# A change to a kernel

A Trainium2 kernel in raw Bass. Each change is traced through the code before it is run; then its result is given, and at the end why.

## The inputs

From the reference program:

~~~python
kernel_name = 'mk_seq_preln_d2_jaxref_r8_2b0eb3'
~~~

The reference program's inputs, by name, type and shape:

~~~text
L0_attn_x: float32 [4, 1024, 128]
L0_attn_ln1_g: float32 [128]
L0_attn_ln1_b: float32 [128]
L0_attn_Wq: float32 [128, 1024]
L0_attn_bq: float32 [1024]
L0_attn_Wk: float32 [128, 1024]
L0_attn_bk: float32 [1024]
L0_attn_Wv: float32 [128, 1024]
L0_attn_bv: float32 [1024]
L0_attn_Wg: float32 [128, 1024]
L0_attn_bg: float32 [1024]
L0_attn_decay_logit: float32 [16]
L0_attn_Wo: float32 [1024, 128]
L0_attn_bo: float32 [128]
L0_attn_ln2_g: float32 [128]
L0_attn_ln2_b: float32 [128]
L0_attn_W1: float32 [128, 512]
L0_attn_b1: float32 [512]
L0_attn_W2: float32 [512, 128]
L0_attn_b2: float32 [128]
L0_ffn_Wg: float32 [128, 16]
L0_ffn_bg: float32 [16]
L0_ffn_bias: float32 [16]
L0_ffn_W1: float32 [16, 128, 256]
L0_ffn_b1: float32 [16, 256]
L0_ffn_W2: float32 [16, 256, 128]
L0_ffn_b2: float32 [16, 128]
L1_attn_Wq: float32 [128, 128]
L1_attn_bq: float32 [128]
L1_attn_Wk: float32 [128, 128]
L1_attn_bk: float32 [128]
L1_attn_Wv: float32 [128, 128]
L1_attn_bv: float32 [128]
L1_attn_Wo: float32 [128, 128]
L1_attn_bo: float32 [128]
L1_ffn_Wq: float32 [128, 128]
L1_ffn_bq: float32 [128]
L1_ffn_Wk: float32 [128, 128]
L1_ffn_bk: float32 [128]
L1_ffn_Wv: float32 [128, 128]
L1_ffn_bv: float32 [128]
L1_ffn_Wo: float32 [128, 128]
L1_ffn_bo: float32 [128]
L1_ffn_Wg: float32 [128, 8]
L1_ffn_bg: float32 [8]
L1_ffn_W1: float32 [8, 128, 512]
L1_ffn_b1: float32 [8, 512]
L1_ffn_W2: float32 [8, 512, 128]
L1_ffn_b2: float32 [8, 128]
L1_ffn_g1: float32 [128]
L1_ffn_be1: float32 [128]
L1_ffn_g2: float32 [128]
L1_ffn_be2: float32 [128]
~~~

## The kernel

This version passes the check below. Parts that the changes do not touch are left out, as marked.

~~~python
import numpy as np
import concourse.bass as bass
from concourse import mybir
from contextlib import ExitStack, contextmanager
F32 = mybir.dt.float32
F32R = mybir.dt.float32r
U32 = mybir.dt.uint32
ALU = mybir.AluOpType
ACT = mybir.ActivationFunctionType
AX = mybir.AxisListType
B, L, D = 4, 1024, 128
P = 128
NT = L // P
HALF = 512
NH = L // HALF
TPH = HALF // P
CH = 16 * 64 // P
FF = 512 // P
HEADS, DH = 16, 8
# ... lines 20 to 28 stand in the diff
                ("ln2_g", 1), ("ln2_b", 1), ("b1", FF),
                ("att0_bq", 1), ("att0_bk", 1), ("att0_bqr", 1), ("att0_bkr", 1),
                ("att1_bq", 1), ("att1_bk", 1), ("att1_bqr", 1), ("att1_bkr", 1)):
# ... lines 32 to 36 left out
GATES = {name: i for i, name in enumerate(("moe0_bg", "moe0_bias", "moe1_bg"))}
FIRST_LOADS = 12
INV = 8
PLACES = 8
# ... lines 41 to 47 stand in the diff
@contextmanager
def stage(nc, *names):
    with ExitStack() as ctx:
        sems = [ctx.enter_context(nc.semaphore(n)) for n in names]
# ... lines 52 to 54 left out
        first = 0
        for n in range(1, len(numbers) + 1):
            if n == len(numbers) or numbers[n] != numbers[n - 1] + 1:
                nc.gpsimd.sem_clear(range(numbers[first], numbers[n - 1] + 1))
                first = n
# ... lines 60 to 62 left out
    def link(ins):
        done[0] += 1
        ins.then_inc(sem, 1)
        eng.wait_ge(sem, done[0])
    return link
NORM = ("step", "var_ready", "std_ready", "tile_ready", "turned", "y_copied")
def norm_vector(dve, t, sems, src, dst, twice=None, row_gain=None, row_shift=None):
    step, var_ready, std_ready, tile_ready = sems[:4]
    link = chain(dve, step)
    ways = 1 if twice is None else 2
    var, std, rstd, tmp = (t[k][:, 0:ways, :] for k in ("var", "std", "rstd", "tmp"))
    for i in range(NT):
        last = dve.bn_stats(t["stats"][:, i, :], src[:, i, :])
    link(last)
    for i in range(NT):
        last = dve.bn_aggr(t["mv"][:, i, :], t["stats"][:, i, :])
    link(last)
    last = dve.tensor_scalar(t["var"][:, 0, :], t["mv"][:, :, 1], EPS, None, ALU.add)
    if twice is not None:
        last = dve.tensor_scalar(t["var"][:, 1, :], t["mv"][:, :, 1], 1 + EPS, EPS * EPS, ALU.mult, ALU.add)
# ... lines 83 to 89 left out
    for way, to in ((1, twice), (0, dst)):
# ... lines 91 to 101 left out
def norm_scalar_root(act, t, sems, ways=1):
    act.wait_ge(sems[1], 1)
    act.activation(t["std"][:, 0:ways, :], t["var"][:, 0:ways, :], ACT.Sqrt).then_inc(sems[2], 1)
def norm_scalar_copy(act, t, sems, dst_t, gain=None, shift=None, bank0=0):
    turned, y_copied = sems[4:6]
# ... lines 107 to 113 left out
def norm_tensor(pe, t, sems, dst, bank0=0):
# ... lines 115 to 129 left out
    with stage(nc, *NORM, "high", "w_high") as (block, *sems, high, w_high):
        @block.sync
        def _(sp):
            sp.wait_ge(t["first_loaded"], 16 * (FIRST_LOADS - 4))
        @block.vector
        def _(dve):
            norm_vector(dve, t, sems, t["x"](), t["xn"], twice=t["yn"])
            for i in range(4):
                dve.wait_ge(w_high, i + 1)
                dve.tensor_tensor(w.low[:, i, :], t["ffh"][:, i, :], w.high[:, i, :].bitcast(F32),
                                  ALU.subtract)
            take_low_inputs(dve, t, high)
        @block.scalar
        def _(act):
            norm_scalar_root(act, t, sems, 2)
            act.wait_ge(t["weights_loaded"], 16 * 4)
            for i in range(4):
                act.activation(w.high[:, i, :], t["ffh"][:, i, :], ACT.Copy).then_inc(w_high, 1)
            norm_scalar_copy(act, t, sems, t["y_f"], t["col"]("ln1_g"), t["col"]("ln1_b"))
            split_inputs(act, t, sems, high)
        @block.tensor
        def _(pe):
            norm_tensor(pe, t, sems, t["yn"])
def recurrence(nc, t, w):
    units = [(c, h) for c in range(CH) for h in range(NH)]
    NB, LAG, BANKS = 3, 2, 6
    psum, col = t["psum"], t["col"]
# ... lines 157 to 199 left out
            norm_scalar_copy(act, t, sems, t["y_t"], col("ln2_g"), col("ln2_b"))
# ... lines 201 to 228 left out
        def _(pool):
            pool.tensor_tensor(t["x2"][:, :, :], t["xn"][:, :, :], t["row"]("bo"), ALU.add).then_inc(x_added, 1)
            for u in range(len(units)):
                pool.wait_ge(scanned, u + 1)
                pool.wait_ge(dve_used, 2 * u + 2)
                if u >= NB:
                    pool.wait_ge(out_done, u - NB + 1)
                pool.tensor_tensor(t["gated"][:, u % NB, :], t["state"][:, u % 2, :], t["qg"][:, u % 2, :],
                                   ALU.mult).then_inc(gated, 1)
def feed_forward(nc, t, w):
    psum, col = t["psum"], t["col"]
# ... lines 240 to 258 left out
        def _(act):
            norm_scalar_root(act, t, sems, 2)
            for n in range(FF * NH):
                f, h = n // NH, n % NH
                act.wait_ge(hidden, n + 1)
                act.activation(t["ffh"][:, f, h * HALF:(h + 1) * HALF], psum[:, n % 4, :], ACT.Gelu,
                               bias=col("b1", f)).then_inc(gelued, 1)
            norm_scalar_copy(act, t, sems, t["y_f"], t["col"]("ln1_g"), t["col"]("ln1_b"), 4)
            split_inputs(act, t, sems, high)
        @block.gpsimd
        def _(pool):
            link = chain(pool, x_step)
            link(pool.tensor_tensor(t["x"](), t["x"](), t["x2"][:, :, :], ALU.add))
            link(pool.tensor_tensor(t["x"](), t["x"](), t["row"]("b2"), ALU.add))
        @block.vector
        def _(dve):
            norm_vector(dve, t, sems, t["x_next"](), t["xn"], twice=t["yn"])
            take_low_inputs(dve, t, high)
            dve.wait_ge(x_step, 2)
            for h in range(NH):
                dve.wait_ge(out_done, TPH * (h + 1))
                s = slice(h * TPH, (h + 1) * TPH)
                dve.tensor_tensor(t["x"](h * TPH, TPH), psum[:, 6 + h, :].rearrange("p (a d) -> p a d", d=D),
                                  t["x"](h * TPH, TPH), ALU.add)
def pick_two(dve, link, t, layer, E, to_exp, exped):
    lg, mx, ix, sel, wt, tmp = (t[k] for k in ("lg", "mx8", "ix8", "sel", "wt", "tmp2"))
# ... lines 285 to 293 left out
        last = dve.max(mx[:, i, :], lg[:, i, :])
    link(last)
    for i in range(B * NT):
        last = dve.max_index(ix[:, i, :], mx[:, i, :], lg[:, i, :])
# ... lines 298 to 309 left out
def route(nc, t, layer, E, tiles):
    psum, T, TE = t["psum"], B * NT, B * NT * E
    lg, sel, oh0, oh1, both, pos, cnt, upto = (t[k] for k in ("lg", "sel", "oh0", "oh1", "both", "pos", "cnt", "upto"))
# ... lines 313 to 315 left out
    with stage(nc, "step", "to_exp", "exped", "both_ready", "counted") as \
            (block, step, to_exp, exped, both_ready, counted):
        @block.scalar
        def _(act):
            act.wait_ge(to_exp, 1)
            if layer:
                act.activation(lg[:, :, :], lg[:, :, :], ACT.Exp).then_inc(exped, 1)
            else:
                act.activation(t["tmp2"][:, :, 1], t["tmp2"][:, :, 0], ACT.Exp).then_inc(exped, 1)
        @block.tensor
        def _(pe):
            pe.wait_ge(both_ready, 1)
            both_flat = both[:, :, :].rearrange("p t e -> p (t e)")
            pe.matmul(psum[:, 0, 0:TE], t["before"][:, :], both_flat, start=True, stop=True)
            pe.matmul(psum[:, 1, 0:TE], t["ones"][:, :], both_flat, start=True, stop=True).then_inc(counted, 1)
        @block.vector
        def _(dve):
# ... lines 333 to 355 left out
            dve.tensor_reduce(sel[:, :, 0], oh0[:, :, :], AX.X, ALU.add)
            link(dve.tensor_reduce(sel[:, :, 1], oh1[:, :, :], AX.X, ALU.add))
            row = [1, tiles, E]
            link(dve.tensor_tensor(t["ended"][:, 0:tiles, :], iota[0:1, 0:tiles].unsqueeze(2).to_broadcast(row),
# ... lines 360 to 365 stand in the diff
    link(dve.tensor_scalar(x, x, -float(3 * 2 ** 22), None, ALU.add))
def invert(nc, t, tiles):
    psum, T = t["psum"], B * NT
    sel, hi, lo, G = t["sel"], t["hi"], t["lo"], INV
    pairs = 2 * T
    flat = lambda a: a[:, :, :].rearrange("p t k -> p (t k)")
    with stage(nc, "step", "lo_ready", "hi_ready", "used") as (block, step, lo_ready, hi_ready, used):
        @block.vector
        def _(dve):
# ... lines 375 to 378 left out
            for c in range(pairs // G):
                if c >= 2:
                    dve.wait_ge(used, G * (c - 1))
                dve.tensor_tensor(t["lo_hot"][:, c % 2, :, :], t["iota"][:, 0:P].unsqueeze(1).to_broadcast([P, G, P]),
                                  flat(lo)[:, c * G:(c + 1) * G].unsqueeze(2).to_broadcast([P, G, P]),
# ... lines 384 to 402 stand in the diff
                if n % G == 0:
                    pe.wait_ge(lo_ready, n // G + 1)
                pe.wait_ge(hi_ready, n + 1)
# ... lines 406 to 447 stand in the diff
            def up(i):
                pe.wait_ge(x_ready, i + 1)
                pe.wait_ge(staged, i + 1)
                if i >= 2:
                    pe.wait_ge(activated, F * (i - 1))
                for f in range(F):
                    last = pe.matmul(psum[:, 2 + i % 2, f * P:(f + 1) * P],
                                     t["stage"][:, i % NST, W1 + f * P:W1 + (f + 1) * P], t["x_t"][:, i % 2, :],
                                     start=True, stop=True)
                last.then_inc(hidden, 1)
            def down(i):
                pe.wait_ge(activated, F * (i + 1))
                if i >= 2:
                    pe.wait_ge(y_ready, i - 1)
                for f in range(F):
                    last = pe.matmul(psum[:, 4 + i % 2, 0:P], t["hid"][:, i % 2, f, :],
# ... lines 464 to 479 stand in the diff
                for f in range(F):
                    act.activation(t["hid"][:, i % 2, f, :], psum[:, 2 + i % 2, f * P:(f + 1) * P], func,
                                   bias=t["stage"][:, i % NST, B1 + f:B1 + f + 1]).then_inc(activated, 1)
        @block.vector
        def _(dve):
            def x_copy(i):
                dve.wait_ge(turned, i + 1)
                if i >= 2:
                    dve.wait_ge(hidden, i - 1)
                dve.tensor_copy(t["x_t"][:, i % 2, :], psum[:, i % 2, 0:P]).then_inc(x_ready, 1)
# ... lines 490 to 524 stand in the diff
    with stage(nc, *NORM, "done", "logit_step", "stored") as (block, *sems, done, logit_step, stored):
        @block.sync
        def _(sp):
            sp.wait_ge(sems[3], NT)
            sp.dma_start(t["n_rows"][bass.ds(b * L, L), :].rearrange("(i p) d -> p i d", p=P),
                         t["xn"][:, :, :]).then_inc(stored, 16)
            sp.wait_ge(stored, 16)
        if layer == 1:
            @block.gpsimd
            def _(pool):
                pool.wait_ge(sems[3], NT)
                pool.tensor_copy(t["n_view"](), t["xn"][:, :, :])
        @block.scalar
        def _(act):
            norm_scalar_root(act, t, sems)
            norm_scalar_copy(act, t, sems, t["y_t"])
        @block.tensor
        def _(pe):
            norm_tensor(pe, t, sems, t["xn"])
            for i in range(NT):
                pe.wait_ge(sems[5], i // TPH + 1)
                last = pe.matmul(t["psum"][:, 2, i * E:(i + 1) * E], t["y_t"][:, i * P:(i + 1) * P],
                                 w.gate[layer][:, 0:E], start=True, stop=True)
            last.then_inc(done, 1)
        @block.vector
        def _(dve):
            norm_vector(dve, t, sems, src, t["xn"], row_gain=row_gain, row_shift=row_shift)
            v = t["lg"][:, bass.ds(b * NT, NT), :]
            dve.wait_ge(done, 1)
            dve.tensor_tensor(v, t["psum"][:, 2, 0:NT * E].rearrange("p (t e) -> p t e", e=E),
                              t["grow"](f"moe{layer}_bg", E), ALU.add).then_inc(logit_step, 1)
            if layer == 0:
                dve.wait_ge(logit_step, 1)
# ... lines 558 to 573 stand in the diff
        @block.vector
        def _(dve):
            combine(dve, t, b, copied, mixed, lambda i, n: xn[:, i:i + n, :], t["n_view"])
            norm_vector(dve, t, sems, xn, x2, row_gain=t["row"]("g2"), row_shift=t["row"]("be2"))
            dve.wait_ge(sems[3], NT)
            for h in range(NH):
                dve.tensor_tensor(x(h * TPH, TPH), x(h * TPH, TPH), x2[:, h * TPH:(h + 1) * TPH, :],
                                  ALU.add).then_inc(added, 1)
def attention_inputs(nc, t, w, layer, a, b):
# ... lines 583 to 604 stand in the diff
            for n, (k, h) in enumerate(jobs):
                if n >= 2:
                    pe.wait_ge(rot_used, n - 1)
                pe.wait_ge(sems[5], h + 1)
                for i, m in enumerate(((wq, wqr), (wk, wkr))[k]):
                    pe.matmul(psum[:, 2 * (n % 2) + i, :], m, t["y_t"][:, h * HALF:(h + 1) * HALF],
                              start=True, stop=True).then_inc(proj_done, 1)
            for i in range(NT):
                last = pe.matmul(psum[:, 4 + i // TPH, (i % TPH) * P:(i % TPH + 1) * P], t["y_t"][:, i * P:(i + 1) * P],
# ... lines 614 to 617 left out
        def _(dve):
# ... lines 619 to 621 left out
            for n, (k, h) in enumerate(jobs):
# ... lines 623 to 628 left out
                dve.scalar_tensor_tensor(a["ra"][:, n % 2, :], psum[:, 2 * (n % 2), :], col(f"att{layer}_b{name}"),
                                         t["cos"][:, s], ALU.add, ALU.mult).then_inc(rot_a, 1)
                dve.wait_ge(proj_done, 2 * n + 2)
                dve.scalar_tensor_tensor(a["rb"][:, n % 2, :], psum[:, 2 * (n % 2) + 1, :],
                                         col(f"att{layer}_b{name}r"), t["sin"][:, s],
                                         ALU.add, ALU.mult).then_inc(rot_used, 1)
                dve.wait_ge(rot_a, n + 1)
                dve.wait_ge(rot_used, n + 1)
                dve.tensor_tensor(a["rot"][:, n % 2, :], a["ra"][:, n % 2, :], a["rb"][:, n % 2, :],
                                  ALU.add).then_inc(summed, 1)
# ... lines 639 to 645 stand in the diff
        def _(pool):
            def take_low(n):
                k, h = jobs[n]
                s = slice(h * HALF, (h + 1) * HALF)
                hi, lo = ((a["qh"], a["ql"]), (a["kh"], a["kl"]))[k]
                pool.wait_ge(high, n + 1)
                if before:
# ... lines 653 to 663 stand in the diff
            norm_scalar_copy(act, t, sems, t["y_t"], bank0=6)
            for n, (k, h) in enumerate(jobs):
                s = slice(h * HALF, (h + 1) * HALF)
                act.wait_ge(summed, n + 1)
                if before:
                    act.wait_ge(stored, before)
                act.activation((a["qh"], a["kh"])[k][:, s], a["rot"][:, n % 2, :], ACT.Copy).then_inc(high, 1)
UN = GH * NT
NKF = 4
NP = 3 * GH
S_BANK, NS = 0, 3
M_BANK, NM = 3, 2
# ... lines 676 to 681 stand in the diff
    first = [("max", *divmod(u, UN)) for u in range(LEAD)]
    first.insert(UN, ("turn_max", 0, 0))
    for u in range(LEAD, GROUPS * UN):
# ... lines 685 to 696 left out
def attention(nc, t, w, layer, a):
    psum = t["psum"]
    first, plan = fill_plan()
    fills = first + [f for at in plan for f in at]
    number = {f: n for n, f in enumerate(fills)}
    by_act = [f[0] == "turn_o" for f in fills]
    nsteps = GROUPS * STEPS
    heads = ((2, 0), (3, 1))
    units = [j for _ in range(NT) for step in range(2) for j in heads[step]]
    def place(u):
        return u // GH, units[u]
    with stage(nc, "loaded0", "loaded1", "loaded2", "loaded3", "row0", "row1", "cleared", "filled", "used", "turned",
               "scored", "exped", "weighed", "out_copied", "recip", "o_copied") as \
            (block, loaded0, loaded1, loaded2, loaded3, row0, row1, cleared, filled, used, turned,
             scored, exped, weighed, out_copied, recip, o_copied):
        loaded, row = (loaded0, loaded1, loaded2, loaded3), (row0, row1)
# ... lines 713 to 738 stand in the diff
                store_maxima(g)
                if g + 3 < GROUPS:
                    load(g + 3)
        @block.tensor
        def _(pe):
# ... lines 744 to 752 left out
            def fill(f, parts=(0, 1)):
# ... lines 754 to 761 left out
                if kind == "max":
                    i, j = place(u)
# ... lines 764 to 772 stand in the diff
                    done = number["max", g, UN - 1] + 1
                    pe.wait_ge(used, done - sum(by_act[:done]))
                    pe.transpose(psum[0:UN, bank, 0:P], a["mx"][:, g % 2, :], t["ident"][:, :]).then_inc(filled, 1)
                elif kind == "turn_out":
                    pe.wait_ge(out_copied, NH * g + u + 1)
                    for i in range(TPH):
                        last = pe.transpose(psum[:, bank, i * P:(i + 1) * P], a["o_raw"][:, u, i * P:(i + 1) * P],
                                            t["ident"][:, :])
                    last.then_inc(filled, 1)
                elif kind == "turn_o":
                    done = number["turn_out", NG * g + NG - 1, u] + 1
                    pe.wait_ge(used, done - sum(by_act[:done]))
                    for i in range(TPH):
                        last = pe.transpose(psum[:, bank, i * P:(i + 1) * P], a["o"][:, u * TPH + i, :], t["ident"][:, :])
                    last.then_inc(filled, 1)
                else:
                    pe.wait_ge(o_copied, NH * g + u + 1)
                    for i in range(TPH):
                        c = (u * TPH + i) * P
                        last = pe.matmul(psum[:, bank, i * P:(i + 1) * P], t["y_t"][:, c:c + P], w.att[layer][5],
                                         start=True, stop=True)
                    last.then_inc(filled, 1)
            def score(s, j):
                g, (h, i) = s // STEPS, divmod(s % STEPS, NT)
                n = GH * s + j
                if s % STEPS == 0 and j == 0:
# ... lines 799 to 806 stand in the diff
                b, h0 = g // NG, (g % NG) * GH
                pe.wait_ge(exped, GH * (s + 1))
# ... lines 809 to 819 stand in the diff
                two = todo.pop(0) if todo and todo[0][0] == "max" else None
                score(s, 0)
# ... lines 822 to 841 left out
        def _(act):
# ... lines 843 to 864 left out
                    copy_o(s // (NG * STEPS) - 1)
            copy_out(GROUPS - 1, NH - 1)
# ... lines 867 to 874 stand in the diff
                    continue
                dve.wait_ge(filled, n + 1)
                if kind == "max":
                    i, j = place(u)
                    c = NT * j + i
                    dve.tensor_reduce(a["mx"][:, g % 2, c:c + 1], psum[:, bank:bank + 2, :].rearrange("p a d -> p (a d)"),
                                      AX.X, ALU.max).then_inc(used, 1)
# ... lines 882 to 902 left out
def build(nc, x_in, cols_in, rows_in, gates_in, ident_in, cos_in, sin_in, w0_in, wo_in, w1_in, w2_in,
          att_in, gate_in, consts_in, moe0_in, moe1_in, out):
    with ExitStack() as ctx:
        names = {}
        def sb(name, shape, dt=F32, where=ctx):
            names[name] = names.get(name, 0) + 1
            return where.enter_context(nc.sbuf_tensor(f"{name}_{names[name]}", shape, dt))
        t = {}
        t["psum"] = ctx.enter_context(nc.psum_tensor("psum", [P, 8, HALF], F32))
# ... lines 912 to 914 left out
        t["y_t"] = sb("y_t", [P, L])
# ... lines 916 to 918 left out
        t["parts"] = nc.dram_tensor("qk_parts", [B, 2, HEADS, ROWS_QK, L], F32).ap()
# ... lines 920 to 930 left out
        att = sb("att", [P, 2, 6, P])
        w.att = [[att[:, i, k, :] for k in range(6)] for i in range(2)]
        gate_w = sb("gate_w", [P, 2, 16])
# ... lines 934 to 944 stand in the diff
        with stage(nc, "loaded") as (block, loaded):
            @block.sync
            def _(sp):
                for to, of in ((x_all[:, 0:NT, :], x_v[:, 0:NT, :]), (cols[:, :], cols_in), (t["ident"][:, :], ident_in)):
                    sp.dma_start(to, of).then_inc(loaded, 16)
                sp.wait_ge(loaded, 48)
            @block.scalar
            def _(act):
                act.wait_ge(loaded, 48)
                lo, hi = COLS["decay"]
                act.activation(t["decay"][:, :], cols[:, lo:hi], ACT.Sigmoid)
# ... lines 956 to 962 left out
        with ExitStack() as scope:
# ... lines 964 to 976 left out
            for n, (to, of) in enumerate(loads):
                nc.sync.dma_start(to, of).then_inc(t["weights_loaded" if n < 4 else "first_loaded"], 16)
            load_experts(0)
            t["x"] = view(x_all, 0)
            recurrence_start(nc, t, w)
            with nc.Fori(0, B) as b:
# ... lines 983 to 990 stand in the diff
                    t[name] = sb(name, [P, T, E], where=scope)
                for name in ("cnt", "upto", "over"):
                    t[name] = sb(name, [P, E, T], where=scope)
# ... lines 994 to 998 left out
                t["mx8"], t["ix8"] = sb("mx8", [P, T, 8], where=scope), sb("ix8", [P, T, 8], U32, where=scope)
                t["sel"], t["tmp2"] = sb("sel", [P, T, 2], where=scope), sb("tmp2", [P, T, 2], where=scope)
                t["ended"], t["who"] = sb("ended", [1, tiles, E], where=scope), sb("who", [1, tiles], where=scope)
                t["expert_of"] = sb("expert_of", [1, tiles], U32, where=scope)
# ... lines 1003 to 1014 stand in the diff
                nc.sync.dma_start(consts[:, :], consts_in).then_inc(t["moe_loaded"], 16)
                with nc.Fori(0, B) as b:
                    t["x"], t["n_view"] = view(x_all, b), view(n_all, b)
                    prepare(b)
                for eng in (nc.vector, nc.tensor, nc.gpsimd):
# ... lines 1020 to 1044 stand in the diff
                    for name in ("qh", "ql", "kh", "kl"):
# ... lines 1046 to 1067 stand in the diff
                a["mx"] = sb("mx", [P, 2, UN], where=scope)
                a["m_row"] = sb("m_row", [UN, 2, P], F32R, where=scope)
                a["rs"] = sb("rs", [P, 2, TPH, GH], where=scope)
                a["sum"] = [view(target, b) for b in range(B)]
# ... lines 1072 to 1083 stand in the diff
def layout(i):
    def cols(a):
        return np.reshape(a, (-1, P)).T
# ... lines 1087 to 1112 left out
    att = []
    for wq, wk, wv, wo in ((i["L1_attn_Wq"].T, i["L1_attn_Wk"].T, i["L1_attn_Wv"].T, i["L1_attn_Wo"].T),
                           (i["L1_ffn_Wq"], i["L1_ffn_Wk"], i["L1_ffn_Wv"], i["L1_ffn_Wo"])):
        att.append(np.stack([wq, wk, swap(wq), swap(wk), wv, wo], 1))
    gate_w = np.zeros((P, 2, 16), np.float32)
    gate_w[:, 0, :], gate_w[:, 1, 0:8] = i["L0_ffn_Wg"], i["L1_ffn_Wg"]
    consts = np.zeros((P, NCONSTS), np.float32)
# ... lines 1120 to 1128 stand in the diff
        e = w1.shape[0]
        return np.concatenate([
            w1.transpose(1, 0, 2), np.reshape(np.reshape(w2, (e, -1, P, D)).transpose(2, 0, 1, 3), (P, e, -1)),
# ... lines 1132 to 1152 left out
~~~

## The check

Each version is built for the chip and then run in the instruction-level simulator with its race detector on. The run must end, and the outputs must be finite and agree with the reference within bounds. A version can fail by a data race, a semaphore race, a deadlock, NaN or inf, wrong values, a read of memory that it has not written, or a refusal by the build. The simulator fills memory that was never written with NaN and refuses most reads of bytes that still belong to an earlier tile. The race detector takes semaphore waits and drains, with what follows from them, as order. Queue order serves between TensorE's matmuls and transposes, except in the row-tile case below; on another engine it does not order a compute instruction's write after an earlier compute instruction's read, whatever the distance. It also counts as data races, when nothing orders them, two engines on one PSUM bank and 32-partition quadrant, reads included; two matmuls from different row tiles of one tiling mode into one bank and quadrant; and two Pool instructions in which different Q7 cores both read or both write the same 16 partitions, the cores being counted from each operand's start partition. A wait on an engine's compute instruction covers its earlier compute instructions. Most reads of SBUF or PSUM bytes last written under another tensor's name are refused, padding included.

## Change 1, to the kernel above

~~~diff
--- before.py
+++ after.py
@@ -20,9 +20,12 @@
 GH = 4
 NG = HEADS // GH
 GR = GH * DH
-VW = DH + 1
-ROWS_QK = 3 * DH
+VE = DH + 1
+VW = 32
+ROWS_QK = 3 * DH + 1
 PART_STORES = 6
+KT = 32
+KM = KT // GR
 EPS = 1e-5
 COLS, at = {}, 0
 for name, n in (("ln1_g", 1), ("ln1_b", 1), ("bq", CH), ("bk", CH), ("bv", CH), ("bg", CH), ("decay", CH),
@@ -41,7 +44,7 @@
 SLOT_TILES = 80
 CONSTS, at = {}, 0
 for name, n in (("iota", P), ("iota128", B * NT), ("keep", 16 * B * NT), ("before", P), ("ones", P),
-                ("place", 2 * B * NT), ("unfilled", SLOT_TILES)):
+                ("token", B * NT)):
     CONSTS[name] = (at, at + n)
     at += n
 NCONSTS = at
@@ -360,6 +363,7 @@
                                    end[0:1, 0:E].unsqueeze(1).to_broadcast(row), ALU.is_ge))
             link(dve.tensor_reduce(t["who"][:, 0:tiles], t["ended"][:, 0:tiles, :], AX.X, ALU.add))
             dve.tensor_scalar(t["expert_of"][:, 0:tiles], t["who"][:, 0:tiles], float(E - 1), None, ALU.min)
+            dve.tensor_copy(t["slot_of"][:, :, :], sel[:, :, :])
 def floor(dve, link, x, lowest):
     link(dve.tensor_scalar(x, x, -lowest, None, ALU.add))
     link(dve.tensor_scalar(x, x, float(3 * 2 ** 22), None, ALU.add))
@@ -384,19 +388,11 @@
                                   ALU.is_equal).then_inc(lo_ready, 1)
                 for n in range(c * G, (c + 1) * G):
                     dve.tensor_scalar(t["hi_hot"][:, n % (2 * G), 0:tiles], t["iota"][:, 0:tiles],
-                                      flat(hi)[:, n:n + 1], t["place"][:, n:n + 1],
+                                      flat(hi)[:, n:n + 1], t["token"][:, n // 2:n // 2 + 1],
                                       ALU.is_equal, ALU.mult).then_inc(hi_ready, 1)
             dve.wait_ge(used, pairs)
-            v, place, token = psum[:, 2, 0:tiles], t["place_f"][:, 0:tiles], t["token_f"][:, 0:tiles]
-            link(dve.tensor_scalar(token, v, -1.0, 0.0, ALU.add, ALU.max))
-            link(dve.tensor_scalar(token, token, 0.5, None, ALU.mult))
-            floor(dve, link, token, 0.25)
-            link(dve.tensor_scalar(place, v, 0.0, None, ALU.is_equal))
-            link(dve.tensor_tensor(place, place, t["unfilled"][:, 0:tiles], ALU.mult))
-            link(dve.tensor_tensor(place, place, v, ALU.add))
-            link(dve.tensor_scalar(place, place, -1.0, None, ALU.add))
-            dve.tensor_copy(t["token_of"][:, 0:tiles], token)
-            dve.tensor_copy(t["place_of"][:, 0:tiles], place)
+            link(dve.tensor_scalar(t["token_f"][:, 0:tiles], psum[:, 2, 0:tiles], -1.0, 0.0, ALU.add, ALU.max))
+            dve.tensor_copy(t["token_of"][:, 0:tiles], t["token_f"][:, 0:tiles])
         @block.tensor
         def _(pe):
             for n in range(pairs):
@@ -406,42 +402,35 @@
                 last = pe.matmul(psum[:, 2, 0:tiles], t["lo_hot"][:, (n // G) % 2, n % G, :],
                                  t["hi_hot"][:, n % (2 * G), 0:tiles], start=(n == 0), stop=(n == pairs - 1))
                 last.then_inc(used, 1)
-def expert_tiles(nc, t, it, KT, F, func):
+def expert_tiles(nc, t, tiles, F, func):
     psum, W1, W2, B1 = t["psum"], 0, F * P, 2 * F * P
     B2 = B1 + F
     NX, NST = PLACES, 3
-    with stage(nc, "indices", "staged", "turned", "x_ready", "hidden", "activated", "y_done", "y_ready") as \
-            (block, indices, staged, turned, x_ready, hidden, activated, y_done, y_ready):
-        def moved(sems, counts, i):
-            n = i % NX
-            turns = len(range(n, KT, NX))
-            return sems[n], it * (16 * turns) + (counts[n] + 16 * (i // NX + 1))
+    with stage(nc, "staged", "turned", "x_ready", "hidden", "activated", "y_done", "y_ready",
+               *(f"stored{i}" for i in range(NX))) as \
+            (block, staged, turned, x_ready, hidden, activated, y_done, y_ready, *stored):
+        gathered, gathers = t["gathered"], list(t["gathers"])
+        for i in range(NX):
+            t["gathers"][i] += 16 * len(range(i, tiles, NX))
         @block.gpsimd
         def _(pool):
-            pool.tensor_copy(t["token_now"][:, 0:KT], t["token_of"][:, bass.ds(it * KT, KT)]).then_inc(indices, 1)
-            pool.tensor_copy(t["place_now"][:, 0:KT], t["place_of"][:, bass.ds(it * KT, KT)]).then_inc(indices, 1)
-            pool.wait_ge(indices, 2)
-            def gather(i):
+            for i in range(tiles):
                 if i >= NX:
                     pool.wait_ge(turned, i - NX + 1)
                 pool.indirect_dma_start(t["x_in"][:, i % NX, :], None, t["n_rows"],
-                                        bass.IndirectOffsetOnAxis(ap=t["token_now"][:, i:i + 1], axis=0))\
-                    .then_inc(t["gathered"][i % NX], 16)
-            for i in range(NX - 1):
-                gather(i)
-            for i in range(KT):
-                if i + NX - 1 < KT:
-                    gather(i + NX - 1)
-                pool.wait_ge(y_ready, i + 1)
-                pool.indirect_dma_start(t["answers"],
-                                        bass.IndirectOffsetOnAxis(ap=t["place_now"][:, i:i + 1], axis=0),
-                                        t["y_out"][:, i % NX, :], None).then_inc(t["scattered"][i % NX], 16)
-            for i in range(KT - NX, KT):
-                pool.wait_ge(*moved(t["scattered"], t["scatters"], i))
+                                        bass.IndirectOffsetOnAxis(ap=t["token_of"][:, i:i + 1], axis=0))\
+                    .then_inc(gathered[i % NX], 16)
+        @block.sync
+        def _(sp):
+            for i in range(tiles):
+                sp.wait_ge(y_ready, i + 1)
+                sp.dma_start(t["answers"][i * P:(i + 1) * P, :], t["y_out"][:, i % NX, :]).then_inc(stored[i % NX], 16)
+            for i in range(tiles - NX, tiles):
+                sp.wait_ge(stored[i % NX], 16 * (i // NX + 1))
         @block.tensor
         def _(pe):
             def turn(i):
-                pe.wait_ge(*moved(t["gathered"], t["gathers"], i))
+                pe.wait_ge(gathered[i % NX], gathers[i % NX] + 16 * (i // NX + 1))
                 if i >= 2:
                     pe.wait_ge(x_ready, i - 1)
                 pe.transpose(psum[:, i % 2, 0:P], t["x_in"][:, i % NX, :], t["ident"][:, :]).then_inc(turned, 1)
@@ -464,16 +453,16 @@
                                      t["stage"][:, i % NST, W2 + f * P:W2 + (f + 1) * P],
                                      start=(f == 0), stop=(f == F - 1))
                 last.then_inc(y_done, 1)
-            for i in range(KT + 2):
-                if i < KT:
+            for i in range(tiles + 2):
+                if i < tiles:
                     turn(i)
-                if 1 <= i <= KT:
+                if 1 <= i <= tiles:
                     up(i - 1)
                 if i >= 2:
                     down(i - 2)
         @block.scalar
         def _(act):
-            for i in range(KT):
+            for i in range(tiles):
                 act.wait_ge(hidden, i + 1)
                 if i >= 2:
                     act.wait_ge(y_done, i - 1)
@@ -490,35 +479,39 @@
             def y_copy(i):
                 dve.wait_ge(y_done, i + 1)
                 if i >= NX:
-                    dve.wait_ge(*moved(t["scattered"], t["scatters"], i - NX))
+                    dve.wait_ge(stored[i % NX], 16 * (i // NX))
                 dve.tensor_tensor(t["y_out"][:, i % NX, :], psum[:, 4 + i % 2, 0:P],
                                   t["stage"][:, i % NST, B2:B2 + P], ALU.add).then_inc(y_ready, 1)
             def stage_weights(i):
-                e = dve.value_load(t["expert_of"][0:1, bass.ds(it * KT + i, 1)], min_val=0, max_val=t["E"] - 1)
+                e = dve.value_load(t["expert_of"][0:1, i:i + 1], min_val=0, max_val=t["E"] - 1)
                 if i >= NST:
                     dve.wait_ge(y_ready, i - NST + 1)
                 dve.tensor_copy(t["stage"][:, i % NST, :], t["ew"][:, bass.ds(e, 1), :]
                                 .rearrange("p a c -> p (a c)")).then_inc(staged, 1)
             stage_weights(0)
-            for i in range(KT + 2):
-                if i < KT:
+            for i in range(tiles + 2):
+                if i < tiles:
                     x_copy(i)
                 if i >= 2:
                     y_copy(i - 2)
-                if i + 1 < KT:
+                if i + 1 < tiles:
                     stage_weights(i + 1)
-def fetch(sp, t, b, sem):
-    sp.dma_start(t["back"][:, :, :, :], t["answers"][bass.ds(b * (2 * L), 2 * L), :]
-                 .rearrange("(i p k) d -> p i k d", p=P, k=2)).then_inc(sem, 16)
+def fetch(pool, t, b):
+    for i in range(NT):
+        for k in range(2):
+            pool.indirect_dma_start(t["back"][:, b % 2, i, k, :], None, t["answers"],
+                                    bass.IndirectOffsetOnAxis(ap=t["slot_of"][:, b * NT + i, k:k + 1], axis=0))\
+                .then_inc(t["fetched"], 16)
+            t["fetches"] += 16
 def combine(dve, t, b, copied, mixed, out, base):
     dve.tensor_copy(t["w_now"][:, :, :], t["wt"][:, bass.ds(b * NT, NT), :]).then_inc(copied, 1)
     dve.wait_ge(copied, 1)
     for i in range(NT):
-        dve.scalar_tensor_tensor(t["mixed"][:, i, :], t["back"][:, i, 0, :], t["w_now"][:, i, 0:1],
+        dve.scalar_tensor_tensor(t["mixed"][:, i, :], t["back"][:, b % 2, i, 0, :], t["w_now"][:, i, 0:1],
                                  base(i, 1).rearrange("p a d -> p (a d)"), ALU.mult, ALU.add).then_inc(mixed, 1)
     for i in range(NT):
         dve.wait_ge(mixed, i + 1)
-        dve.scalar_tensor_tensor(out(i, 1).rearrange("p a d -> p (a d)"), t["back"][:, i, 1, :],
+        dve.scalar_tensor_tensor(out(i, 1).rearrange("p a d -> p (a d)"), t["back"][:, b % 2, i, 1, :],
                                  t["w_now"][:, i, 1:2], t["mixed"][:, i, :], ALU.mult, ALU.add).then_inc(mixed, 1)
     dve.wait_ge(mixed, 2 * NT)
 def gate_logits(nc, t, w, layer, b, E, src, row_gain=None, row_shift=None):
@@ -558,16 +551,18 @@
                 dve.tensor_tensor(v, v, t["grow"]("moe0_bias", E), ALU.add)
 def finish(nc, t, b):
     xn, x2, x = t["xn"], t["x2"], t["x"]
-    with stage(nc, *NORM, "copied", "mixed", "fetched", "added") as (block, *sems, copied, mixed, fetched, added):
+    with stage(nc, *NORM, "copied", "mixed", "added") as (block, *sems, copied, mixed, added):
         @block.sync
         def _(sp):
-            sp.wait_ge(mixed, 2 * NT)
-            fetch(sp, t, (b + 1) % B, fetched)
             for h in range(NH):
                 sp.wait_ge(added, h + 1)
-                sp.dma_start(t["out_v"][bass.ds(b, 1), :, h * TPH:(h + 1) * TPH, :], x(h * TPH, TPH))\
+                sp.dma_start(t["out_v"][b, :, h * TPH:(h + 1) * TPH, :], x(h * TPH, TPH))\
                     .then_inc(t["out_stored"], 16)
-            sp.wait_ge(fetched, 16)
+        @block.gpsimd
+        def _(pool):
+            if b + 1 < B:
+                fetch(pool, t, b + 1)
+                pool.wait_ge(t["fetched"], t["fetches"])
         @block.scalar
         def _(act):
             norm_scalar_root(act, t, sems)
@@ -583,22 +578,16 @@
     psum, col = t["psum"], t["col"]
     wq, wk, wqr, wkr, wv, wo = w.att[layer]
     jobs = [(k, h) for k in range(2) for h in range(NH)]
-    with stage(nc, *NORM, "proj_done", "rot_used", "summed", "high", "low", "v_done", "rot_a", "fetched",
-               "copied", "mixed") as \
-            (block, *sems, proj_done, rot_used, summed, high, low, v_done, rot_a, fetched, copied, mixed):
+    with stage(nc, *NORM, "proj_done", "rot_used", "summed", "high", "low", "v_done", "rot_a", "copied", "mixed") as \
+            (block, *sems, proj_done, rot_used, summed, high, low, v_done, rot_a, copied, mixed):
         stored, before = t["parts_stored"], PART_STORES * 16 * (B * layer + b)
         @block.sync
         def _(sp):
-            if layer == 0:
-                sp.wait_ge(mixed, 2 * NT)
-                fetch(sp, t, (b + 1) % B, fetched)
             for k, (first, second, third) in enumerate((("qh", "qh", "ql"), ("kh", "kl", "kh"))):
                 for i, part in enumerate((first, second, third)):
                     sp.wait_ge(low if part in ("ql", "kl") else high, NH * (k + 1))
                     sp.dma_start(t["parts"][b, k, :, i * DH:(i + 1) * DH, :],
                                  a[part][:, :].bitcast(F32)).then_inc(stored, 16)
-            if layer == 0:
-                sp.wait_ge(fetched, 16)
         @block.tensor
         def _(pe):
             norm_tensor(pe, t, sems, t["xn"], 6)
@@ -639,7 +628,8 @@
             for h in range(NH):
                 dve.wait_ge(v_done, h + 1)
                 bias = t["rows"][:, ROWS[f"att{layer}_bv"]:ROWS[f"att{layer}_bv"] + 1, :].to_broadcast([P, TPH, D])
-                dve.tensor_tensor(t["v_ext"][:, b * NT + h * TPH:b * NT + (h + 1) * TPH, :, 0:DH],
+                dve.tensor_tensor(t["v_ext"][:, b * NT + h * TPH:b * NT + (h + 1) * TPH, 0:HEADS * VE]
+                                  .rearrange("p i (h c) -> p i h c", c=VE)[:, :, :, 0:DH],
                                   psum[:, 4 + h, :].rearrange("p (i h d) -> p i h d", i=TPH, d=DH),
                                   bias.rearrange("p i (h d) -> p i h d", d=DH), ALU.add)
         @block.gpsimd
@@ -653,11 +643,15 @@
                     pool.wait_ge(stored, before)
                 pool.tensor_tensor(lo[:, s], a["rot"][:, n % 2, :], hi[:, s].bitcast(F32),
                                   ALU.subtract).then_inc(low, 1)
+            if layer == 0 and b + 1 < B:
+                fetch(pool, t, b + 1)
             pool.wait_ge(sems[3], NT)
             pool.tensor_tensor(t["sum"](), (t["x"]() if layer == 0 else t["xn"][:, :, :]),
                                t["row"](f"att{layer}_bo"), ALU.add)
             for n in range(len(jobs)):
                 take_low(n)
+            if layer == 0 and b + 1 < B:
+                pool.wait_ge(t["fetched"], t["fetches"])
         @block.scalar
         def _(act):
             norm_scalar_root(act, t, sems)
@@ -676,6 +670,7 @@
 O_BANK = 7
 STEPS = NH * NT
 LEAD = 40
+WARM = 8
 GROUPS = B * NG
 def fill_plan():
     plan = [[] for _ in range(GROUPS * STEPS + 8)]
@@ -713,26 +708,29 @@
         PIECES = 2 * GH
         @block.gpsimd
         def _(pool):
-            pool.wait_ge(t["parts_stored"], PART_STORES * 16 * B * (layer + 1))
-            pool.memset(a["ks"][:, :, :].bitcast(F32), -1.0).then_inc(cleared, 1)
+            for n in range(NKF):
+                pool.memset(a["qs"][:, n, :].bitcast(F32), 0.0).then_inc(cleared, 1)
+                pool.memset(a["ks"][:, n, :, :].bitcast(F32), 0.0).then_inc(cleared, 1)
         @block.sync
         def _(sp):
             def load(g):
                 if g >= NKF:
                     sp.wait_ge(scored, GH * STEPS * (g - NKF + 1))
+                else:
+                    sp.wait_ge(cleared, 2 * (g + 1))
                 b, h0, n = g // NG, (g % NG) * GH, g % NKF
-                for k, to in enumerate((a["qs"], a["ks"])):
-                    for j in range(GH):
-                        sp.dma_start(to[GR * j:GR * j + ROWS_QK, n, :].bitcast(F32), t["parts"][b, k, h0 + j, :, :])\
-                            .then_inc(loaded[n], 16)
+                for j in range(GH):
+                    r = slice(GR * j, GR * j + ROWS_QK)
+                    sp.dma_start(a["qs"][r, n, :].bitcast(F32), t["parts"][b, 0, h0 + j, :, :]).then_inc(loaded[n], 16)
+                    sp.dma_start(a["ks"][r, n, j % KM, :].bitcast(F32), t["parts"][b, 1, h0 + j, :, :])\
+                        .then_inc(loaded[n], 16)
             def store_maxima(g):
                 sp.wait_ge(turned, g + 1)
                 for j in range(GH):
-                    r = GR * j + ROWS_QK
+                    r = GR * j + ROWS_QK - 1
                     sp.dma_start(a["qs"][r:r + 1, g % NKF, :].bitcast(F32).rearrange("r (i c) -> r i c", c=P),
                                  a["m_row"][NT * j:NT * (j + 1), g % 2, :].bitcast(F32)).then_inc(row[g % 2], 16)
             sp.wait_ge(t["parts_stored"], PART_STORES * 16 * B * (layer + 1))
-            sp.wait_ge(cleared, 1)
             for g in range(3):
                 load(g)
             for g in range(GROUPS):
@@ -764,9 +762,9 @@
                     if u == 0 and parts[0] == 0:
                         pe.wait_ge(loaded[g % NKF], 16 * 2 * GH * (g // NKF + 1))
                     for h in parts:
-                        r = slice(GR * j, GR * j + ROWS_QK)
+                        r = slice(j // KM * KT, (j // KM + 1) * KT)
                         last = pe.matmul(psum[:, bank + h, :], a["qs"][r, g % NKF, i * P:(i + 1) * P],
-                                         a["ks"][r, g % NKF, h * HALF:(h + 1) * HALF], start=True, stop=True)
+                                         a["ks"][r, g % NKF, j % KM, h * HALF:(h + 1) * HALF], start=True, stop=True)
                     if parts[-1] == 1:
                         last.then_inc(filled, 1)
                 elif kind == "turn_max":
@@ -799,8 +797,8 @@
                     pe.wait_ge(row[g % 2], 16 * GH * (g // 2 + 1))
                 if n >= NS:
                     pe.wait_ge(exped, n - NS + 1)
-                r = slice(GR * j, GR * j + ROWS_QK + 1)
-                pe.matmul(psum[:, S_BANK + n % NS, :], a["ks"][r, g % NKF, i * P:(i + 1) * P],
+                r = slice(j // KM * KT, (j // KM + 1) * KT)
+                pe.matmul(psum[:, S_BANK + n % NS, :], a["ks"][r, g % NKF, j % KM, i * P:(i + 1) * P],
                           a["qs"][r, g % NKF, h * HALF:(h + 1) * HALF], start=True, stop=True).then_inc(scored, 1)
             def weigh(s):
                 g, (h, i) = s // STEPS, divmod(s % STEPS, NT)
@@ -809,11 +807,13 @@
                 if i == 0 and (g or h):
                     pe.wait_ge(out_copied, NH * g + h)
                 for j in range(GH):
-                    last = pe.matmul(psum[GR * j:GR * j + VW, O_BANK, :], t["v_ext"][:, b * NT + i, h0 + j, :],
+                    last = pe.matmul(psum[GR * j:GR * j + VW, O_BANK, :], t["v_ext"][:, b * NT + i, VE * (h0 + j):VE * (h0 + j) + VW],
                                      a["p"][:, (GH * s + j) % NP, :], start=(i == 0), stop=(i == NT - 1))
                 last.then_inc(weighed, 1)
-            for f in first:
+            for n, f in enumerate(first):
                 fill(f)
+                if n >= len(first) - WARM:
+                    pe.matmul(psum[:, S_BANK, 0:HALF // 2], w.att[layer][5], t["y_t"][:, 0:HALF // 2], start=True, stop=True)
             for s in range(nsteps):
                 todo = list(plan[s])
                 one = todo.pop(0) if todo and todo[0][0] == "max" else None
@@ -867,8 +867,7 @@
             copy_o(B - 1)
         @block.vector
         def _(dve):
-            dve.memset(psum[:, O_BANK, :], 0.0).then_inc(recip, 1)
-            recips = 1
+            recips = 0
             for n, (kind, g, u) in enumerate(fills):
                 bank = M_BANK + 2 * (n % NM)
                 if kind == "turn_o":
@@ -934,11 +933,12 @@
         w.gate = [gate_w[:, i, :] for i in range(2)]
         t["wt"], t["w_now"] = sb("wt", [P, B * NT, 2]), sb("w_now", [P, NT, 2])
         t["n_rows"] = nc.dram_tensor("n_rows", [B * L, D], F32).ap()
-        t["answers"] = nc.dram_tensor("answers", [2 * B * L + SLOT_TILES * P, D], F32).ap()
+        t["answers"] = nc.dram_tensor("answers", [SLOT_TILES * P, D], F32).ap()
+        t["slot_of"] = sb("slot_of", [P, B * NT, 2], U32)
         t["parts_stored"], t["out_stored"] = (ctx.enter_context(nc.semaphore(n)) for n in ("parts_stored", "out_stored"))
-        t["gathered"], t["scattered"] = ([ctx.enter_context(nc.semaphore(f"{n}{i}")) for i in range(PLACES)]
-                                         for n in ("gathered", "scattered"))
-        t["gathers"], t["scatters"] = [0] * PLACES, [0] * PLACES
+        t["gathered"] = [ctx.enter_context(nc.semaphore(f"gathered{i}")) for i in range(PLACES)]
+        t["gathers"] = [0] * PLACES
+        t["fetched"], t["fetches"] = ctx.enter_context(nc.semaphore("fetched")), 0
         def view(tiles, b):
             return lambda i=0, n=NT: tiles[:, bass.ds(b * NT + i, n), :]
         x_v = x_in.rearrange("b (i p) d -> p (b i) d", p=P)
@@ -983,8 +983,8 @@
                 t["x"], t["x_next"] = view(x_all, b), view(x_all, (b + 1) % B)
                 recurrence(nc, t, w)
                 feed_forward(nc, t, w)
-        def mixture(layer, E, F, func, rounds, KT, prepare):
-            W, tiles, T = 2 * F * P + F + D, rounds * KT, B * NT
+        def mixture(layer, E, F, func, tiles, prepare):
+            W, T = 2 * F * P + F + D, B * NT
             with ExitStack() as scope:
                 t["E"] = E
                 for name in ("lg", "oh0", "oh1", "both", "pos"):
@@ -1003,12 +1003,8 @@
                 t["stage"] = sb("stage", [P, 3, W], where=scope)
                 t["hi"], t["lo"] = sb("hi", [P, T, 2], where=scope), sb("lo", [P, T, 2], where=scope)
                 t["lo_hot"], t["hi_hot"] = sb("lo_hot", [P, 2, INV, P], where=scope), sb("hi_hot", [P, 2 * INV, tiles], where=scope)
-                for name in ("place_f", "token_f"):
-                    t[name] = sb(name, [P, tiles], where=scope)
-                for name in ("place_of", "token_of"):
-                    t[name] = sb(name, [P, tiles], U32, where=scope)
-                for name in ("place_now", "token_now"):
-                    t[name] = sb(name, [P, KT], U32, where=scope)
+                t["token_f"] = sb("token_f", [P, tiles], where=scope)
+                t["token_of"] = sb("token_of", [P, tiles], U32, where=scope)
                 for name in ("x_in", "y_out"):
                     t[name] = sb(name, [P, PLACES, D], where=scope)
                 t["x_t"], t["hid"] = sb("x_t", [P, 2, P], where=scope), sb("hid", [P, 2, F, P], where=scope)
@@ -1020,25 +1016,21 @@
                     eng.wait_ge(t["moe_loaded"], 32 * (layer + 1))
                 route(nc, t, layer, E, tiles)
                 invert(nc, t, tiles)
-                with nc.Fori(0, rounds) as it:
-                    expert_tiles(nc, t, it, KT, F, func)
-                for n in range(PLACES):
-                    for counts in (t["gathers"], t["scatters"]):
-                        counts[n] += 16 * rounds * len(range(n, KT, PLACES))
+                expert_tiles(nc, t, tiles, F, func)
         def fetch_first(scope):
-            t["back"] = sb("back", [P, NT, 2, D], where=scope)
+            t["back"] = sb("back", [P, 2, NT, 2, D], where=scope)
             t["mixed"] = sb("mixed", [P, NT, D], where=scope)
-            with stage(nc, "fetched") as (block, fetched):
-                @block.sync
-                def _(sp):
-                    fetch(sp, t, 0, fetched)
-                    sp.wait_ge(fetched, 16)
-        mixture(0, 16, 2, ACT.Relu, 4, 20, lambda b: gate_logits(nc, t, w, 0, b, 16, t["x"]()))
+            with stage(nc) as (block,):
+                @block.gpsimd
+                def _(pool):
+                    fetch(pool, t, 0)
+                    pool.wait_ge(t["fetched"], t["fetches"])
+        mixture(0, 16, 2, ACT.Relu, 80, lambda b: gate_logits(nc, t, w, 0, b, 16, t["x"]()))
         experts.close()
         for layer in range(2):
             with ExitStack() as scope:
                 a = {}
-                t["v_ext"] = sb("v_ext", [P, B * NT, HEADS, VW], where=scope)
+                t["v_ext"] = sb("v_ext", [P, B * NT, HEADS * VE + VW - VE], where=scope)
                 target = (x_all, n_all)[layer]
                 with ExitStack() as inner:
                     t["cos"], t["sin"] = sb("cos", [P, L], where=inner), sb("sin", [P, L], where=inner)
@@ -1046,22 +1038,34 @@
                         a[name] = sb(name, [P, L], F32R, where=inner)
                     for name in ("ra", "rb", "rot"):
                         a[name] = sb(name, [P, 2, HALF], where=inner)
-                    with stage(nc, "loaded") as (block, loaded):
+                    with stage(nc, "loaded", "row_set", "rows_stored") as (block, loaded, row_set, rows_stored):
                         @block.sync
                         def _(sp):
                             sp.dma_start(t["cos"][:, :], cos_in).then_inc(loaded, 16)
                             sp.dma_start(t["sin"][:, :], sin_in).then_inc(loaded, 16)
+                            if layer == 0:
+                                sp.wait_ge(row_set, 2)
+                                for b in range(B):
+                                    for k, name in enumerate(("ra", "rb")):
+                                        sp.dma_start(t["parts"][b, k, :, ROWS_QK - 1, :].rearrange("h (a c) -> h a c", a=2),
+                                                     a[name][0:HEADS, :, :]).then_inc(rows_stored, 16)
+                                sp.wait_ge(rows_stored, 16 * 2 * B)
                             sp.wait_ge(loaded, 32)
+                        if layer == 0:
+                            @block.vector
+                            def _(dve):
+                                dve.memset(a["ra"][0:HEADS, :, :], 0.0).then_inc(row_set, 1)
+                                dve.memset(a["rb"][0:HEADS, :, :], -1.0).then_inc(row_set, 1)
                         @block.gpsimd
                         def _(pool):
-                            pool.memset(t["v_ext"][:, :, :, DH:VW], 1.0)
+                            pool.memset(t["v_ext"][:, :, :], 1.0)
                     if layer == 0:
                         fetch_first(inner)
                     for b in range(B):
                         t["x"], t["sum"] = view(x_all, b), view(target, b)
                         attention_inputs(nc, t, w, layer, a, b)
                 a["qs"] = sb("qs", [P, NKF, L], F32R, where=scope)
-                a["ks"] = sb("ks", [P, NKF, L], F32R, where=scope)
+                a["ks"] = sb("ks", [P, NKF, KM, L], F32R, where=scope)
                 a["p"] = sb("p", [P, NP, HALF], where=scope)
                 a["o_raw"] = sb("o_raw", [P, NH, HALF], where=scope)
                 a["o"] = t["x2"]
@@ -1072,12 +1076,12 @@
                 attention(nc, t, w, layer, a)
         room_for_experts(8, 4)
         load_experts(1)
-        mixture(1, 8, 4, ACT.Gelu, 3, 24,
+        mixture(1, 8, 4, ACT.Gelu, 72,
                 lambda b: gate_logits(nc, t, w, 1, b, 8, t["n_view"](), t["row"]("g1"), t["row"]("be1")))
         experts.close()
         with ExitStack() as scope:
             fetch_first(scope)
-            with nc.Fori(0, B) as b:
+            for b in range(B):
                 t["x"], t["n_view"] = view(x_all, b), view(n_all, b)
                 finish(nc, t, b)
             nc.sync.wait_ge(t["out_stored"], 16 * NH * B)
@@ -1120,9 +1124,7 @@
     for name, value in (("iota", np.arange(P)), ("iota128", P * np.arange(B * NT)),
                         ("keep", np.arange(16 * B * NT) % (B * NT) != 0), ("before", r[:, None] < r[None, :]),
                         ("ones", np.ones(P)),
-                        ("place", 1 + (2 * P * np.arange(B * NT)[:, None] + 2 * r[:, None, None]
-                                       + np.arange(2)).reshape(P, -1)),
-                        ("unfilled", 1 + 2 * B * L + P * np.arange(SLOT_TILES) + r[:, None])):
+                        ("token", 1 + P * np.arange(B * NT) + r[:, None])):
         consts[:, CONSTS[name][0]:CONSTS[name][1]] = value
     def expert_weights(name):
         w1, w2, b1, b2 = (i[name + n] for n in ("W1", "W2", "b1", "b2"))
~~~

### Trace

1. Hunks in order.
- Constants: VE=9, VW=32, ROWS_QK=25, KT=32, KM=1. Const "token" replaces "place" and "unfilled".
- `route`: adds a `slot_of` copy.
- `invert`: yields token indices only.
- `expert_tiles`: loses its outer loop. SP stores answers in slot order through `stored0..7`.
- `fetch`: now 16 Pool gathers into `back[:, b % 2]`, counted by `fetched`.
- `finish` and `attention_inputs`: Pool fetches. The V write uses a flat `v_ext`.
- `attention`: Pool zeroes `qs` and `ks` with `cleared`. Loads take 25 rows, matmuls 32 rows. WARM matmuls go into bank 0, and the bank 7 memset goes.
- `build`: new shapes for `answers`, `slot_of`, `v_ext`, `back`, `ks`; constant rows are stored into `parts`; the `finish` loop is unrolled.

2. Token values. Do they survive inversion? Pair n has token column n//2, value 1+128t+p. After `-1.0, 0.0, ALU.add, ALU.max`, pair n=5 at partition 3 gives 128·2+3=259, the row of `n_rows`. An unfilled slot sums to 0, becomes max(-1,0)=0 and reads row 0, which is written. No `place_of` is needed any longer, since answers are kept by slot and `slot_of` copies `sel` after its linked reduce.

3. `expert_tiles` with 80 tiles. Gather i=8 waits `turned` 1, so `x_in` slot 0 has been read. PE waits `gathered[0]` at the old base +16, and at i=79 slot 7 waits base +16·10; the base list is copied before `t["gathers"][i] +=` advances it. `y_copy` i=8 waits `stored[0]` at 16·1, the store of tile 0; i=79 waits `stored[7]` at 144, tile 71. The final SP loop waits 160 on each of the eight. Only one store per slot is in flight, so partial increments cannot be mistaken. At 72 tiles the final count is 144. All answers have landed before the stage ends.

4. Fetch. Batch 0 goes to `back` half 0 in `fetch_first`, ending on `pool.wait_ge(t["fetched"], t["fetches"])` at 256. In batch 0, Pool gathers batch 1 into half 1 while `combine` reads half 0; in batch 3 the guard `b + 1 < B` issues nothing. The half overwritten was last read in the preceding stage. Each wait demands the full cumulative total. `slot_of` is U32, written by DVE, and is allocated outside the mixture scope, so it survives to these gathers.

5. Constant rows of `parts`. Who writes row 24? `ra[0:16]` is 0.0 and `rb[0:16]` is -1.0, both ahead of `sp.wait_ge(row_set, 2)`. Eight DMAs store them and SP waits `rows_stored` 128, before DVE reuses `ra` and `rb`. The q/k stores cover rows 0 to 23 only, so row 24 persists into layer 1.

6. V and weigh. Width is 144+23=167; head 15 reads 135..166. Everything is set to 1.0 first, then each head's eight value columns are filled. Head h's stationary block holds its nine columns first and the neighbours after, finite. Output rows 32j..32j+31 fill all 128 partitions of bank 7, so the removed memset leaves no unwritten output row. `recips` starts at 0 together with the dropped increment; other uses of `recip` are left out.

7. Score and max matmuls. With KM=1 the row slices are 32j..32j+31, legal tile starts. Rows 25..31 are zero from Pool. For max, q row 24 is 0, so the -1 in k contributes nothing; `store_maxima(g)` writes row 24 only after `turned`, which follows the group's max matmuls. `loaded` reaches 8 DMAs ·16=128, matching `16 * 2 * GH * (g // NKF + 1)`. Group 4's load waits `scored` 64 and resets row 24.

8. WARM matmuls. They write bank 0, columns 0..255, reading `y_t` and the sixth attention weight, both finite from earlier stages. They precede the first score in TensorE order, and `copy_o` comes after later `filled` counts. They run full height against 32-row tiles, hence not two row tiles of one mode.

9. The `cleared` memsets. Old Pool code began with `pool.wait_ge(t["parts_stored"], PART_STORES * 16 * B * (layer + 1))` before touching `ks`. That line is removed; Pool now starts directly at `pool.memset(a["qs"][:, n, :].bitcast(F32), 0.0)`. What was it protecting? `qs` and `ks` are allocated in `scope` after the `inner` stack closes, so they take the bytes that `inner` held. In order from the base: `cos` 0–4 KiB, `sin` 4–8, then `qh`, `ql`, `kh`, `kl` at 8–24 KiB (names from the printed loop), `ra`, `rb`, `rot` after. `qs` takes 4·1024·4 bytes = 16 KiB, so 0–16; `ks` takes 16 KiB, 16–32. Thus `qs` n=2 lies on `qh`, n=3 on `ql`, `ks` n=0 on `kh`, n=1 on `kl`. The exact offsets assume stack-like reuse, but these 32 KiB are placed just where `inner` was freed.

10. Are the stores from those bytes finished by then? In `attention_inputs` SP issues six stores per batch: `sp.dma_start(t["parts"]..., a[part][:, :].bitcast(F32)).then_inc(stored, 16)`, and nothing follows it in the block. The next batch's ACT and Pool wait `stored` at `before`, which for b=3, layer 0 is 6·16·3=288: batches 0 to 2 only. Batch 3's six stores bring it to 384. In layer 0 that value is awaited only by SP in `attention`, `sp.wait_ge(t["parts_stored"], ...)`. Could Pool inherit it? Its eight memsets have no preceding wait in the block, and `cleared` goes from Pool to SP, the wrong direction. The old fetch wait on SP was on `fetched`, not on the stores.

11. Could the stage boundary order it? Lines 52–54 and 60–62 are left out. A stage knows only its own semaphores, and `parts_stored` lives outside the stages because its stores outlast one. An engine barrier orders only the issue of these SP stores; per the Trainium skill's DMA page, the ordering available to the author is the completion semaphore. So the batch-3 DMA reads of `qh`, `ql`, `kh`, `kl` and Pool's memsets on the same bytes stay unordered, in both layers.

12. Remaining: the `loads` wait `cleared` 2(g+1), with g=3 at 8, so DMA writes follow the memsets. `finish` with Python b indexes `out_v[b, ...]` plainly, and its fetch for b+1 uses the opposite half of `back`.

13. Weighing: everything in the experts, gathers, padding and counts closes on printed lines. The one open fault is Pool zeroing the freed q/k tiles while their last stores to `parts` may still be reading them, because the `parts_stored` wait left Pool with the old memset. The detector would see it whatever the timing; had it gone unflagged, zeros might reach `parts` as wrong values. The forecast is a data race at the start of layer 0's `attention`, with the unseen stage code the main doubt.

Verdict before the run: it fails with a data race (chance of passing: 12 in 100).

### Result

The version read memory that it had not written, or went out of bounds.

~~~text
RuntimeError: Attempt to read data for sbuf tensor kh_1 (id: 79) accessed memory that's potentially conflicting with
  - ks_1 (line 908, 
~~~

## Trying a fix

Steps 9 to 11 found this fault. The message's `kh_1` is layer 0's key tile, still read by a batch-3 store, and `ks_1` is the tile Pool zeroes over it. Pool needs the `parts_stored` count of 384 before its first memset, and 768 in layer 1.

~~~diff
--- before.py
+++ after.py
@@ -709,4 +709,5 @@
         @block.gpsimd
         def _(pool):
+            pool.wait_ge(t["parts_stored"], PART_STORES * 16 * B * (layer + 1))
             for n in range(NKF):
                 pool.memset(a["qs"][:, n, :].bitcast(F32), 0.0).then_inc(cleared, 1)
~~~

The wait puts all eight memsets after every store that reads `qh`, `ql`, `kh` or `kl`, in both layers. It adds no allocation and no cycle, because all the stores were issued in earlier stages and need nothing from Pool. SP's own wait stays. The remaining risk is a second fault hidden behind this one: the left-out waits on `recip`, the wider attention tiles, or the unrolled `finish`. Chance of passing: 83 in 100.

The patched version passed the check.

The pass confirms that Pool's early zeroing was the fault and that restoring its count cures it; the patched version was not run on a chip. The wait orders a little more than this fault needs: by step 9's offsets `qs` places 0 and 1 lie on `cos` and `sin`, which no store to `parts` counted by `parts_stored` reads, yet their memsets wait too. A wait on SP at the end of batch 3's `attention_inputs` would likely serve, if the left-out stage boundary carries it to Pool.

## Why change 1 failed

The rule that decides the case is the stated check's: most reads of bytes last written under another tensor's name are refused, this late store's among them. Before the change, Pool's wait on `parts_stored` stood ahead of its memset, so no store still had the freed tiles to read.

A chip could be harmed too: the Trainium skill's DMA page makes the completion semaphore the author's ordering, so zeros could be stored to `parts` (not run).

The trace in hindsight. Steps 9 to 11 reached the cause, and their counts hold. Step 13 chose the wrong first failure. "The detector would see it whatever the timing" assumed that a race report comes before anything else.

Here the reader is a late DMA, and the overwriter is a memset under another tensor's name. Pool starts with no wait, and its second memset, `a["ks"][:, 0, :, :]`, falls on the old key tile by step 9's own offsets. Following the late store to its read after that memset would have shown the refused read. Step 13's alternative, zeros reaching `parts` as wrong values, would meet the same refusal first in the simulator.

No second fault was named, and none appeared: the patched version passed with that one wait added.

To carry over. When a change removes a semaphore wait ahead of a write into space freed by a closed scope, check whether DMAs still read the old tile there. If the overwriter has another tensor's name and the old tile's read can run after that write, weigh this checker's refused read ahead of a race report.
